# A change to a kernel

A Trainium2 kernel in Tile. Each change is traced through the code before it is run; then its result is given, and at the end why.

## The inputs

From the reference program:

~~~python
kernel_name = 'mk_gps_d1_gnn_r16_3d0857'
~~~

The reference program's inputs, by name, type and shape:

~~~text
x: float32 [3125, 256]
src: int32 [100000]
dst: int32 [100000]
edge_attr_3: float32 [100000, 3]
L0_gnn_W1: float32 [256, 259]
L0_gnn_b1: float32 [256]
L0_gnn_W2: float32 [256, 512]
L0_mix_Wq: float32 [4, 256, 256]
L0_mix_Wk: float32 [4, 256, 256]
L0_mix_Wv: float32 [4, 256, 256]
L0_mix_Wo: float32 [4, 256, 256]
L0_mix_bo: float32 [4, 256]
L0_mix_ln1_g: float32 [4, 256]
L0_mix_ln1_b: float32 [4, 256]
L0_mix_W1: float32 [4, 256, 1024]
L0_mix_b1: float32 [4, 1024]
L0_mix_W2: float32 [4, 1024, 256]
L0_mix_b2: float32 [4, 256]
L0_mix_ln2_g: float32 [4, 256]
L0_mix_ln2_b: float32 [4, 256]
L0_ffn_gate_w: float32 [256, 16]
L0_ffn_gate_b: float32 [16]
L0_ffn_w1: float32 [16, 256, 512]
L0_ffn_b1: float32 [16, 512]
L0_ffn_w2: float32 [16, 512, 256]
L0_ffn_b2: float32 [16, 256]
L0_ffn_gamma: float32 [256]
L0_ffn_beta: float32 [256]
~~~

## The kernel

This version passes the check below. Parts that the changes do not touch are left out, as marked.

~~~python
from contextlib import ExitStack
import concourse.bass as bass
import concourse.tile as tile
from concourse import mybir
from concourse.masks import make_identity
from concourse._compat import with_exitstack
F32 = mybir.dt.float32
I32 = mybir.dt.int32
AF = mybir.ActivationFunctionType
ALU = mybir.AluOpType
AX = mybir.AxisListType
PSUM = bass.MemoryType.PSUM
DRAM = bass.MemoryType.DRAM
N = 3125
D = 256
P = 128
TP = 125
NT = N // TP
KC = D // P
NE = 100000
NCH = (NE + P - 1) // P
G = 8
NG = (NCH + G - 1) // G
NCP = NG * G
# ... lines 25 to 30 left out
HEADS = 8
DH = D // HEADS
FF = 1024
NF = FF // P
BLOCKS = [range(0, 4), range(4, 8), range(8, 12), range(12, 16), range(16, 20), range(20, 23),
          range(23, NT)]
BT = 4
E = 16
K = 2
EF = 512
NEF = EF // P
ST = 2 * P
CAP = -(-N // P) * P
NFE = 4
NFS = 17
NFT = 20
NFX = (K * N + E * (P - 1)) // ST
NSL = E * CAP + (NFX + NFE) * ST
# ... lines 49 to 55 left out
def gps_layer(ctx: ExitStack, tc: tile.TileContext, a, out):
    nc = tc.nc
    def cols(t0, n=1):
        return slice(t0 * TP, (t0 + n) * TP)
    def by_parts(queue, dst, src):
        for p in (slice(0, TP // 16 * 16), slice(TP // 16 * 16, TP)):
            queue.dma_start(dst[p], src[p])
    def by_tile(rows):
        return rows.rearrange("(p t) d -> p t d", t=NT)
    consts = ctx.enter_context(tc.tile_pool(name="consts", bufs=1))
    ident = consts.tile([P, P], F32, name="ident")
    make_identity(nc, ident)
    xm = consts.tile([TP, NT, D], F32, name="xm")
    mv = consts.tile([TP, NT, 2], F32, name="mv")
    rstd = consts.tile([TP, NT], F32, name="rstd")
    def stats(pool, src, t):
        st = pool.tile([TP, 6], F32, tag="bnst", name="bnst", bufs=3)
        nc.vector.bn_stats(st, src)
        nc.vector.bn_aggr(mv[:, t, :], st)
# ... lines 75 to 78 left out
    tables = ctx.enter_context(tc.tile_pool(name="tables", bufs=1, space=DRAM))
    ynodes = tables.tile([N, D], F32, name="ynodes")
    slots = tables.tile([NSL, 3], I32, name="slots")
# ... lines 82 to 88 left out
        for _ in range(3):
# ... lines 90 to 99 left out
    SP = [mybir.EngineType.SP]
    def registers(to, ap, most):
        to.extend(nc.values_load_multi_w_load_instructions(
            ap, engines=SP, min_val=0, max_val=most,
# ... lines 104 to 178 left out
    with ExitStack() as ph:
        big = ph.enter_context(tc.tile_pool(name="big", bufs=1))
        wts = ph.enter_context(tc.tile_pool(name="wts", bufs=1))
        tmp = ph.enter_context(tc.tile_pool(name="tmp", bufs=1))
        edges_only = ph.enter_context(ExitStack())
        edge = edges_only.enter_context(tc.tile_pool(name="edge", bufs=2))
# ... lines 185 to 187 left out
        def mm_tile(name):
            return psum.tile([P, 512], F32, tag="mm", name=name)
# ... lines 190 to 196 left out
        qT = big.tile([P, KC, N], F32, name="qT")
# ... lines 198 to 209 left out
        msum = big.tile([P, KC, D + 1], F32, name="msum")
# ... lines 211 to 214 left out
        slot = edge.tile([P, W], F32, name="slot", bufs=1)
# ... lines 216 to 223 left out
        wt = {}
        def load(l, *names):
            for k in names:
                rows, n = a["mix_" + k].shape[1:]
                wt[k] = wts.tile([P, rows // P, n], F32, tag=k.lower(), name="w" + k.lower())
                nc.sync.dma_start(wt[k], a["mix_" + k][l].rearrange("(c p) n -> p c n", p=P))
# ... lines 230 to 244 left out
        def windows():
            nc.gpsimd.iota(slot, pattern=[[1, W]], base=0, channel_multiplier=0,
                           allow_small_or_imprecise_dtypes=True)
# ... lines 248 to 252 left out
            for s0 in range(0, NS, NG):
                part = least[:, s0:s0 + NG]
# ... lines 255 to 257 left out
                nc.vector.tensor_reduce(lcol[:NG], ps, axis=AX.X, op=ALU.min)
                yield
                ps = mm_tile("base_ps")[:, :NG]
                nc.tensor.transpose(ps, lcol[:NG].to_broadcast([NG, P]), ident[:NG, :NG])
                nc.vector.tensor_copy(part, ps)
            nc.vector.tensor_copy(base_i, least[:1, :])
            nc.vector.tensor_tensor(strips, strips, least[:, :, None].to_broadcast([P, NS, SC]),
# ... lines 265 to 269 left out
            nc.vector.tensor_reduce(most, drel, axis=AX.X, op=ALU.max)
            yield
            ps = mm_tile("most_ps")[:1, :P]
            nc.tensor.transpose(ps, most, ident)
            nc.vector.tensor_reduce(most[:1], ps, axis=AX.X, op=ALU.max)
            nc.vector.tensor_scalar(far_i, most[:1], float(W), None, op0=ALU.is_ge)
        groups_ = {}
        def load_chunk(c):
# ... lines 278 to 283 left out
            if j % (G // 2) == 0:
                gats.append(edge.tile([P, 2, SC, D], F32, name="gat", bufs=6))
            nc.gpsimd.indirect_dma_start(
                out=gats[-1][:, (j // SC) % 2, j % SC, :], out_offset=None, in_=proj,
                in_offset=bass.IndirectOffsetOnAxis(ap=src_i[:, c:c + 1], axis=0))
# ... lines 289 to 294 stand in the diff
                for c in range(KC):
                    nc.tensor.transpose(pt[:, c, :], osb[:, c * P:(c + 1) * P], ident)
# ... lines 297 to 302 stand in the diff
                for i in range(SC):
                    for s in range(S):
                        nc.tensor.matmul(pq[s * W:(s + 1) * W, :], hot[:, s * SC + i, :],
                                         gats[s // 2][:, s % 2, i, :], start=(i == 0), stop=(i == SC - 1))
                osbs[g - 1] = edge.tile([P, D], F32, name="osb")
                nc.scalar.copy(osbs[g - 1], pq)
        def message_step(g):
            if g % 2 == 0:
                bases.extend(nc.values_load_multi_w_load_instructions(
                    base_i[:, g * S:min((g + 2) * S, NS)], engines=[mybir.EngineType.DVE],
                    min_val=0, max_val=N - 1,
                    skip_runtime_bounds_check_because="a dst is a node")[1])
            gats, ea = groups_[g]
            pws = [mm_tile("pw") for _ in range(S)]
# ... lines 317 to 325 left out
            nc.vector.tensor_tensor(hot, slot[:, None, :].to_broadcast([P, G, W]),
                                    drel[:, g * G:(g + 1) * G, None].to_broadcast([P, G, W]),
                                    op=ALU.is_equal)
            groups_[g] = gats, hot
        LEAD = 1.25
        due = [(c / G + 1 / G - LEAD, 0, load_chunk, c) for c in range(NCP)]
        due += [(g, 1, sum_step, g) for g in range(1, NG + 2)]
        due += [(g + 0.5, 2, message_step, g) for g in range(NG)]
        due.sort(key=lambda e: e[:2])
        due.reverse()
        scale = float(DH) ** -0.25
        NB = len(BLOCKS)
        attention = NT * (KC * D + 2 * KC * TP + 3 * KC * P + KC * (D + 1))
        forward = NT * (KC * D + KC * P + NF * KC * TP + NF * D)
        at_end = sum(len(r) * (2 * KC * TP + KC * D + 2 * KC * P + KC * (D + 1)) for r in BLOCKS[-2:])
# ... lines 341 to 346 stand in the diff
            nonlocal place
# ... lines 348 to 354 stand in the diff
                    mark = None
                step(i)
        def fill(kind):
            while due and due[-1][1] in (0, kind):
                _, k, step, i = due.pop()
# ... lines 360 to 365 stand in the diff
            nc.vector.tensor_scalar(dst[:, 1, :], ps[:, 1, :], lnp[:, l, which, 1:2],
                                    lnp[:, l, which + 1, 1:2], op0=ALU.mult, op1=ALU.add)
        def pairs(b):
            r = BLOCKS[b]
            return [(r[q[0]], q[0], len(q)) for q in groups(len(r), 2)]
        st = {}
        stage0 = tmp.tile([P, NF * BT * TP], F32, tag="gT", name="stage0")
        pj0 = tmp.tile([TP, BT, D], F32, tag="xh", name="pj0")
        pjs = [pj0, stage0[:TP, 2 * KC * BT * TP:][:, :BT * D].rearrange("p (i d) -> p i d", d=D)]
        def stage_xn(b):
            r = BLOCKS[b]
            n = len(r)
            for t in r:
                stats(tmp, xm[:, t, :], t)
            rs = tmp.tile([TP, 3, 2, BT], F32, name="rs", bufs=3)
            st["rs", b] = rs
            v = mv[:, r[0]:r[-1] + 1, 1]
            if n < BT:
                nc.vector.memset(rs[:, 0], 1.0)
            nc.vector.tensor_scalar(rs[:, 0, 0, :n], v, EPS, None, op0=ALU.add)
            nc.vector.scalar_tensor_tensor(rs[:, 0, 1, :n], rs[:, 0, 0, :n], EPS, v, op0=ALU.mult, op1=ALU.add)
            nc.vector.tensor_mul(rs[:, 0, 1, :n], rs[:, 0, 1, :n], rs[:, 0, 0, :n])
            rsqrt(rs[:, 1], rs[:, 0], rs[:, 2])
            for i, t in enumerate(r):
                nc.vector.tensor_scalar(xm[:, t, :], xm[:, t, :], mv[:, t, 0:1], rs[:, 1, 0, i:i + 1],
                                        op0=ALU.subtract, op1=ALU.mult)
            nc.vector.tensor_mul(rs[:, 2, 0, :], rs[:, 0, 0, :], rs[:, 1, 1, :])
        def stage_xh1(b):
            for i, t in enumerate(BLOCKS[b]):
                nc.scalar.activation(xh1s[b % 2][:, i, :D], xm[:, t, :], AF.Copy,
                                     scale=st["rs", b][:, 2, 0, i:i + 1])
# ... lines 397 to 405 left out
        def stage_proj(b):
# ... lines 407 to 415 left out
            by_parts(nc.sync, by_tile(proj)[:, r[0]:r[-1] + 1, :], pj[:, :len(r), :])
        def stage_stats(b):
            for t in BLOCKS[b]:
                stats(tmp, xm[:, t, :], t)
        def stage_ln1(b):
            r = BLOCKS[b]
            finish_stats(r)
            xh1 = xh1s[b % 2]
            for i, t in enumerate(r):
                normalize(xh1[:, i, :D], xm[:, t, :], t)
        def stage_t1(l, b):
            hT = tmp.tile([P, KC, BT * TP], F32, tag="hT", name="hT", bufs=2)
            st["hT", b] = hT
            for t0, o, n in pairs(b):
                ps = transposed(xh1s[b % 2][:, o:o + n, :D], n, "hT_ps")
                affine(hT[:, :, cols(o, n)], ps, l, 0)
                worked(n * KC * P, hT[:1, 1, o * TP:o * TP + 1])
        def stage_k(l, b):
            hT, m = st["hT", b], len(BLOCKS[b]) * TP
            old, new = kmax[(b + 1) % 2], kmax[b % 2]
            here = new if b == 0 else tmp.tile([P, KC], F32, name="here", bufs=2)
            pss = []
            for c in range(KC):
                ps = mm_tile("k_ps")[:, :m]
                for h in range(KC):
                    nc.tensor.matmul(ps, wt["Wk"][:, h, c * P:(c + 1) * P], hT[:, h, :m],
                                     start=(h == 0), stop=(h == KC - 1))
                nc.vector.tensor_reduce(here[:, c:c + 1], ps, axis=AX.X, op=ALU.max)
# ... lines 444 to 481 stand in the diff
            st["ek", b] = ek
            for t0, o, n in pairs(b):
                ps = mm_tile("ek_ps")[:TP].rearrange("p (i d) -> p i d", d=D)
                for i in range(n):
                    for c in range(KC):
# ... lines 487 to 500 stand in the diff
                                     start=(i == 0), stop=(i == n - 1))
                if b == 0:
                    nc.vector.tensor_copy(msum[:, c, :], ps)
                else:
# ... lines 505 to 511 stand in the diff
            nc.sync.dma_start(bo, rows_bcast(a["mix_bo"][l], P))
            mean = tmp.tile([P, KC, D], F32, tag="pj", name="mean", bufs=2)
            ksr = tmp.tile([P, KC], F32, name="ksr")
# ... lines 515 to 528 stand in the diff
                    nc.tensor.matmul(ps[:, c, :], wt["Wv"][:, h, c * P:(c + 1) * P],
                                     meanT[:, h, c * P:(c + 1) * P],
# ... lines 531 to 556 stand in the diff
            xh = tmp.tile([TP, BT, D], F32, name="xh")
# ... lines 558 to 563 stand in the diff
            h2T = tmp.tile([P, KC, BT * TP], F32, name="h2T")
            st["h2T", b] = h2T
            for t0, o, n in pairs(b):
                ps = transposed(st["xh", b][:, o:o + n, :], n, "h2T_ps")
                affine(h2T[:, :, cols(o, n)], ps, l, 2)
                worked(n * KC * P, h2T[:1, 1, o * TP:o * TP + 1])
        def stage_f1(l, b, fs=range(NF)):
            m = len(BLOCKS[b]) * TP
            if fs[0] == 0:
                st["gT", b] = tmp.tile([P, NF, BT * TP], F32, name="gT")
            gT = st["gT", b]
            for f in fs:
                ps = mm_tile("f1_ps")[:, :m]
                for c in range(KC):
                    nc.tensor.matmul(ps, wt["W1"][:, c, f * P:(f + 1) * P], st["h2T", b][:, c, :m],
                                     start=(c == 0), stop=(c == KC - 1))
                nc.scalar.activation(gT[:, f, :m], ps, AF.Gelu, bias=ffb[:, l, f:f + 1])
                worked(KC * m, gT[:1, f, :1])
        def stage_f2(l, b, part=slice(None)):
            for t0, o, n in pairs(b)[part]:
                ps = mm_tile("f2_ps")[:TP].rearrange("p (i d) -> p i d", d=D)
                for i in range(n):
                    for f in range(NF):
                        nc.tensor.matmul(ps[:, i, :], st["gT", b][:, f, cols(o + i)], wt["W2"][:, f, :],
                                         start=(f == 0), stop=(f == NF - 1))
                    if i + 1 < n:
                        worked(NF * D)
                xs = xm[:, t0:t0 + n, :]
                nc.vector.tensor_add(xs, xs, ps[:, :n, :])
                worked(NF * D, xm[:1, t0, :1])
        def load_update(b):
            r = BLOCKS[b]
            n = len(r)
            xnT = tmp.tile([P, KC, BT * TP], F32, tag="hT", name="xnT", bufs=2)
            nc.sync.dma_start(xnT[:, :, :n * TP], xnT_d[:, :, cols(r[0], n)])
            hl = tmp.tile([TP, BT, D], F32, tag=("qs", "ek")[b % 2], name="hl")
            ss = tmp.tile([TP, 3, BT], F32, name="ss", bufs=2)
            st["update", b] = xnT, hl, ss
        hNv = hNT[:, :, :N].rearrange("p c (q t) -> p c t q", t=NT)
        def stage_g(b, part=slice(None)):
            xnT, hl, ss = st["update", b]
            for t0, o, n in pairs(b)[part]:
                ps = mm_tile("h_ps")[:TP].rearrange("p (i d) -> p i d", d=D)
                for i in range(n):
                    for c in range(KC):
                        nc.tensor.matmul(ps[:, i, :], xnT[:, c, cols(o + i)], w2x[:, c, :],
                                         start=(c == 0), stop=False)
                    for c in range(KC):
                        nc.tensor.matmul(ps[:, i, :], hNv[:, c, t0 + i, :], w2n[:, c, :],
                                         start=False, stop=(c == KC - 1))
                nc.scalar.activation(hl[:, o:o + n, :], ps[:, :n, :], AF.Relu)
                for i in range(o, o + n):
                    sq = tmp.tile([TP, D], F32, tag="pj", name="sq", bufs=2)
                    nc.vector.scalar_tensor_tensor(sq, hl[:, i, :], 1.0, hl[:, i, :], op0=ALU.mult,
                                                   op1=ALU.mult, accum_out=ss[:, 0, i:i + 1])
        def add_update(b, adder=nc.gpsimd):
            r = BLOCKS[b]
            n = len(r)
            _, hl, ss = st.pop(("update", b))
            xr = tmp.tile([TP, BT, D], F32, tag="ekT", name="xr")
            by_parts(nc.sync, xr[:, :n, :], xv[:, r[0]:r[-1] + 1, :])
            xs = xm[:, r[0]:r[-1] + 1, :]
            adder.tensor_add(xs, xs, xr[:, :n, :])
            nc.vector.tensor_scalar(ss[:, 0, :n], ss[:, 0, :n], 1e-24, None, op0=ALU.max)
            rsqrt(ss[:, 1, :n], ss[:, 0, :n], ss[:, 2, :n])
            for i, t in enumerate(r):
                nc.vector.scalar_tensor_tensor(xm[:, t, :], hl[:, i, :], ss[:, 1, i:i + 1], xm[:, t, :],
                                               op0=ALU.mult, op1=ALU.add)
        mo = b2 = None
        def start_layer(l):
            nonlocal b2
# ... lines 635 to 640 stand in the diff
            prepared = windows()
            stage_xn(0)
            stage_xnT(0)
            stage_xh1(0)
            stage_proj(0)
            stage_xn(1)
            stage_t1(0, 0)
            for b in range(NB):
                stage_k(0, b)
                if b + 2 < NB:
                    stage_xn(b + 2)
                if b < NB - 1:
                    stage_q(0, b)
                else:
                    held = True
                if b > 1:
                    next(prepared, None)
                if b > 0:
                    stage_m(0, b - 1)
                if b + 1 < NB:
                    stage_xnT(b + 1)
                    stage_xh1(b + 1)
                    if b > 1:
                        next(prepared, None)
                    stage_proj(b + 1)
                    stage_t1(0, b + 1)
# ... lines 667 to 673 stand in the diff
                        pass
                    spread = True
# ... lines 676 to 696 stand in the diff
                    if b > 0:
                        stage_t1(l + 1, b - 1)
                    if b + 1 < NB:
                        stage_ln2(b + 1)
                    stage_f2(l, b)
                    stage_stats(b)
                    if b == NB - 1:
                        stage_ln1(b)
                        held = True
                        fill(2)
                    if b > 0:
                        stage_k(l + 1, b - 1)
                    if b + 1 < NB:
                        stage_t2(l, b + 1)
                    if b > 0:
                        stage_q(l + 1, b - 1)
                    if b < NB - 1:
# ... lines 714 to 724 stand in the diff
                step(i)
        def any_order():
            table = dram.tile([ROWS, D], F32, name="table")
            before = edge.tile([P, P], F32, tag="least", name="before", bufs=1)
            spare = edge.tile([P, 1], F32, name="spare", bufs=1)
            nc.vector.memset(before, 1.0)
            nc.gpsimd.affine_select(out=before, in_=before, compare_op=ALU.is_gt, fill=0.0, base=0,
                                    pattern=[[-1, P]], channel_multiplier=1)
            nc.gpsimd.iota(spare, pattern=[[0, 1]], base=N, channel_multiplier=1,
                           allow_small_or_imprecise_dtypes=True)
# ... lines 735 to 737 left out
            def chunk(e0, n):
# ... lines 739 to 767 left out
                pw = mm_tile("pw").rearrange("p (i d) -> p i d", i=2)
# ... lines 769 to 773 left out
                nc.gpsimd.indirect_dma_start(
                    out=table, out_offset=bass.IndirectOffsetOnAxis(ap=idx[:n], axis=0),
                    in_=osb[:n, :], in_offset=None, compute_op=ALU.add)
# ... lines 777 to 779 left out
            for t in range(NT):
                gat = edge.tile([P, G // 2, D], F32, name="gat", bufs=6)
                nc.sync.dma_start(gat[:TP, :1, :], table[t * TP:(t + 1) * TP, None, :])
                nc.vector.tensor_copy(hNT[:, :, cols(t)], transposed(gat[:TP, :1, :], 1, "tab_ps"))
# ... lines 784 to 788 left out
        gates = ph.enter_context(tc.tile_pool(name="gates", bufs=1))
# ... lines 790 to 792 left out
            nc.sync.dma_start(w, a["gnn_W2"][k:k + D].rearrange("(c p) n -> p c n", p=P))
        gw = gates.tile([P, KC, E], F32, name="gw")
        gb = gates.tile([P, E], F32, name="gb")
        beta = gates.tile([P, D], F32, name="beta")
        nc.sync.dma_start(gw, a["ffn_gate_w"].rearrange("(c p) n -> p c n", p=P))
# ... lines 798 to 823 stand in the diff
        whichf = gates.tile([TP, NT, K], F32, name="whichf")
        hot = gates.tile([TP, NT * K, E], F32, name="hot")
        sel = gates.tile([TP, NT, E], F32, name="sel")
        run = gates.tile([TP, NT + 1, E], F32, name="run")
        pos = gates.tile([TP, NT, E], F32, name="pos")
        gate = gates.tile([TP, NT, K], F32, name="gate")
# ... lines 830 to 847 stand in the diff
            by = gates.tile([1, 3, n], F32, name=name + "by")
            some = gates.tile([1, E], F32, name=name + "some")
            nc.vector.tensor_tensor_scan(upto, one[:1], cnt, 0.0, op0=ALU.mult, op1=ALU.add)
            nc.vector.scalar_tensor_tensor(some, upto, -float(ST), slot0, op0=ALU.mult, op1=ALU.add)
            nc.vector.scalar_tensor_tensor(some, cnt, float(ST), some, op0=ALU.mult, op1=ALU.add)
# ... lines 853 to 855 left out
            nc.vector.tensor_tensor(done, upto[:, None, :].to_broadcast([1, n, E]),
                                    tid[:, :n, None].to_broadcast([1, n, E]), op=ALU.is_le)
            nc.vector.tensor_reduce(by[:, 0], done, axis=AX.X, op=ALU.add)
            nc.vector.tensor_mul(done, done, some[:, None, :].to_broadcast([1, n, E]))
            nc.vector.tensor_reduce(by[:, 1], done, axis=AX.X, op=ALU.add)
            nc.vector.scalar_tensor_tensor(by[:, 1], tid[:, :n], float(ST), by[:, 1], op0=ALU.mult, op1=ALU.add)
            nc.vector.tensor_scalar(by[:, 1], by[:, 1], taken[:, :1], None, op0=ALU.add)
            nc.vector.tensor_scalar(by[:, 2], tid[:, :n], upto[:, E - 1:], None, op0=ALU.is_lt)
            nc.vector.tensor_sub(by[:, 1], by[:, 1], spare)
            nc.vector.tensor_mul(by[:, 1], by[:, 1], by[:, 2])
            nc.vector.tensor_add(to[:, 1], by[:, 1], spare)
            nc.vector.tensor_scalar(to[:, 0], by[:, 0], float(E - 1), None, op0=ALU.min)
            return upto
        cnt_i = gates.tile([TP, E], I32, name="cnt_i")
        def tiles_of(name, t, rest):
            cnt = gates.tile([TP, E], F32, name=name)
            nc.vector.tensor_sub(cnt, run[:, t, :], run[:, 0, :])
            nc.vector.tensor_scalar(cnt_i, cnt, float(rest), None, op0=ALU.add)
            nc.vector.tensor_scalar(cnt_i, cnt_i, ST.bit_length() - 1, None, op0=ALU.logical_shift_right)
# ... lines 875 to 890 left out
        e_nodes, e_weights, e_t, e_1, _, e_2 = expert_stages(here_tile, mm_tile, mm_tile)
# ... lines 892 to 907 left out
        def stage_yn(b):
# ... lines 909 to 918 left out
            xs = xm[:, r[0]:r[-1] + 1, :]
# ... lines 920 to 926 left out
        def stage_logits(b):
            r = BLOCKS[b]
            t0, n = r[0], len(r)
# ... lines 930 to 948 left out
            nc.vector.reciprocal(gate[:, tt, 0], gsum[:, tt])
            nc.vector.tensor_mul(gate[:, tt, 1], gate[:, tt, 1], gate[:, tt, 0])
            nc.vector.tensor_copy(rec.bitcast(F32)[:, tt, :, 2], gate[:, tt, :])
        def stage_ranks(b):
            r = BLOCKS[b]
            t0, n = r[0], len(r)
            tt, kk = slice(t0, t0 + n), slice(t0 * K, (t0 + n) * K)
            hk = hot[:, kk, :].rearrange("p (t k) e -> p t k e", k=K)
            ps = mm_tile("rank_ps")[:TP, :2 * BT * E].rearrange("p (b t e) -> p b t e", b=2, e=E)
            nc.tensor.matmul(ps[:, 0, :n, :], earlier, sel[:, tt, :], start=True, stop=True)
            nc.tensor.matmul(ps[:, 1, :n, :], every, sel[:, tt, :], start=True, stop=True)
            for i, t in enumerate(r):
                nc.vector.tensor_add(run[:, t + 1, :], run[:, t, :], ps[:, 1, i, :])
            nc.vector.tensor_add(pos[:, tt, :], run[:, tt, :], ps[:, 0, :n, :])
            mine = gates.tile([TP, BT, K, E], F32, name="mine")
            nc.vector.tensor_mul(mine[:, :n], hk, pos[:, tt, None, :].to_broadcast([TP, n, K, E]))
            nc.vector.tensor_reduce(at_f[:, kk], mine[:, :n].rearrange("p t k e -> p (t k) e"),
                                    axis=AX.X, op=ALU.add)
            nc.vector.tensor_copy(at[:, kk], at_f[:, kk])
            for t in r:
                for k in range(K):
                    i = nc.gpsimd.indirect_dma_start(
                        out=slots, out_offset=bass.IndirectOffsetOnAxis(
                            ap=at[:, t * K + k:t * K + k + 1], axis=0),
                        in_=rec[:, t, k, :], in_offset=None)
                    tc.declare_no_dep(i.ins, group="dispatch", reason="every slot has one node")
                    tc.add_to_no_dep_group("dispatch", i.ins)
        with tc.manual_schedule(engines=in_order - {mybir.EngineType.Pool}):
            start_layer(last)
            load_update(0)
# ... lines 979 to 995 stand in the diff
                    adder = nc.gpsimd if b + 2 < NB else nc.vector
                    stage_ln2(b + 1, adder)
                    add_update(b + 1, adder)
                if b == NB - 2:
                    for x in early:
# ... lines 1001 to 1003 left out
                stage_f1(last, b, range(NF // 2, NF))
                if b + 2 < NB:
                    load_update(b + 2)
                    stage_g(b + 2)
                if b > 0:
                    stage_yT(b - 1)
                stage_f2(last, b, slice(0, 1))
                if b > 0:
                    stage_logits(b - 1)
                if b + 1 < NB:
                    stage_t2(last, b + 1)
                stage_f2(last, b, slice(1, 2))
# ... lines 1016 to 1018 left out
                if b == NB - 3:
                    early_loads(BLOCKS[b][0])
            stage_yn(NB - 1)
            e_t(early[0])
            e_1(early[0])
            stage_yT(NB - 1)
# ... lines 1025 to 1043 left out
        nc.vector.scalar_tensor_tensor(slot0, had, float(ST), slot0, op0=ALU.mult, op1=ALU.add)
# ... lines 1045 to 1047 left out
    with ExitStack() as ph:
        big = ph.enter_context(tc.tile_pool(name="big2", bufs=1))
        wts = ph.enter_context(tc.tile_pool(name="wts2", bufs=4))
        tmp = ph.enter_context(tc.tile_pool(name="tmp2", bufs=2))
        ps_f = ph.enter_context(tc.tile_pool(name="ps_f", bufs=4, space=PSUM))
        psum = ph.enter_context(tc.tile_pool(name="psum2", bufs=4, space=PSUM))
        def mm_tile(name):
            return psum.tile([P, 512], F32, tag="mm", name=name)
# ... lines 1056 to 1058 left out
        which_e, first, rest, loaded = [], [], [], set()
# ... lines 1060 to 1072 left out
        bufs = dict(ids=lambda: tmp.tile([P, 2, 3], I32, name="ids", bufs=9),
                    yg=lambda: wts.tile([P, 2, D], F32, name="yg", bufs=6),
                    ew=lambda: wts.tile([P, EW], F32, name="ew"),
                    ygT=lambda: tmp.tile([P, KC, ST], F32, name="ygT"),
                    hs=lambda: tmp.tile([P, NEF, ST], F32, name="hs"),
                    hb=lambda: tmp.tile([P, EF], F32, name="hb"),
# ... lines 1079 to 1081 left out
        def run_tiles(order):
            with tc.manual_schedule(engines={mybir.EngineType.PE, mybir.EngineType.Activation}):
                m = len(order)
                xs = [load_slots(*o) for o in order[:3]]
# ... lines 1086 to 1113 left out
        more = [nc.values_load(more_i[:, i:i + 1], min_val=0, max_val=1,
# ... lines 1115 to 1131 left out
        def sums(r):
            for q in groups(len(r), 2):
                t0, m = r[q[0]], len(q)
# ... lines 1135 to 1160 left out
        with tc.manual_schedule(engines={mybir.EngineType.PE, mybir.EngineType.Activation, mybir.EngineType.DVE}):
            last = None
            for r in parts:
# ... lines 1164 to 1168 left out
                last = r, tt
            stored(*last)
def device_arrays(inputs):
    import numpy as np
    i = {k: np.asarray(v) for k, v in inputs.items()}
    fill = NCP * P - NE
# ... lines 1175 to 1215 left out
~~~

## The check

Each version is built for the chip and then run in the instruction-level simulator with its race detector on. The run must end, and the outputs must be finite and agree with the reference within bounds. A version can fail by a data race, a semaphore race, a deadlock, NaN or inf, wrong values, a read of memory that it has not written, or a refusal by the build. The simulator fills memory that was never written with NaN and refuses most reads of bytes that still belong to an earlier tile. Tile gives a tile its slot at its first write; tiles of one tag take their slots in the order in which the code first writes them, while other ready work may be reordered; a deadlock over slots is found when the kernel is built. The race detector takes semaphore waits and drains, with what follows from them, as order. Queue order serves between TensorE's matmuls and transposes, except in the row-tile case below; on another engine it does not order a compute instruction's write after an earlier compute instruction's read, whatever the distance. It also counts as data races, when nothing orders them, two engines on one PSUM bank and 32-partition quadrant, reads included; two matmuls from different row tiles of one tiling mode into one bank and quadrant; and two Pool instructions in which different Q7 cores both read or both write the same 16 partitions, the cores being counted from each operand's start partition. A wait on an engine's compute instruction covers its earlier compute instructions. Most reads of SBUF or PSUM bytes last written under another tensor's name are refused, padding included.

## Change 1, to the kernel above

~~~diff
--- before.py
+++ after.py
@@ -289,6 +289,9 @@
         bases = []
         osbs = {}
         def sum_step(g):
+            sum_win(g)
+            sum_pq(g)
+        def sum_win(g):
             if g >= 2:
                 osb = osbs.pop(g - 2)
                 pt = mm_tile("win_ps")[:, :KC * P].rearrange("p (c m) -> p c m", c=KC)
@@ -297,6 +300,7 @@
                 for s in range(S):
                     win = hNT[:, :, bass.ds(bases[(g - 2) * S + s], W)]
                     nc.vector.tensor_add(win, win, pt[:, :, s * W:(s + 1) * W])
+        def sum_pq(g):
             if 1 <= g <= NG:
                 gats, hot = groups_.pop(g - 1)
                 pq = ps_s.tile([P, D], F32, name="pq")
@@ -341,6 +345,7 @@
         total = (DEPTH - 1) * (attention + forward) - (DEPTH - 1) * (at_end + BT * KC * D)
         place = -LEAD
         held = False
+        only_loads = False
         spread = False
         tick = tmp.tile([1, 1], F32, name="tick")
         def worked(columns, mark=None):
@@ -348,7 +353,7 @@
             if not spread or held:
                 return
             place += columns * (NG + 1 + LEAD) / total
-            while due and due[-1][0] <= place:
+            while due and due[-1][0] <= place and not (only_loads and due[-1][1]):
                 _, kind, step, i = due.pop()
                 if kind == 0 and mark is not None:
                     nc.gpsimd.tensor_copy(tick, mark)
@@ -360,6 +365,14 @@
                 step(i)
                 if k == kind:
                     return
+        def fill_win():
+            while due and due[-1][1] in (0, 1):
+                _, k, step, i = due.pop()
+                if k == 1:
+                    sum_win(i)
+                    return lambda: sum_pq(i)
+                step(i)
+            return lambda: None
         def affine(dst, ps, l, which):
             nc.scalar.activation(dst[:, 0, :], ps[:, 0, :], AF.Identity,
                                  scale=lnp[:, l, which, 0:1], bias=lnp[:, l, which + 1, 0:1])
@@ -444,38 +457,48 @@
                 pss.append(ps)
             if b > 0:
                 nc.vector.tensor_max(new, here, old)
-                alpha = tmp.tile([P, KC], F32, name="alpha", bufs=2)
-                st["alpha", b] = alpha
-                nc.vector.tensor_sub(alpha, old, new)
-                nc.scalar.activation(alpha, alpha, AF.Exp, scale=scale)
             neg = tmp.tile([P, KC], F32, name="neg", bufs=2)
             nc.vector.tensor_scalar(neg, new, -scale, None, op0=ALU.mult)
             ekT = tmp.tile([P, KC, BT * TP], F32, name="ekT")
             st["ekT", b] = ekT
             for c in range(KC):
                 nc.scalar.activation(ekT[:, c, :m], pss[c], AF.Exp, scale=scale, bias=neg[:, c:c + 1])
+            if b > 0:
+                alpha = tmp.tile([P, KC], F32, name="alpha", bufs=2)
+                st["alpha", b] = alpha
+                nc.vector.tensor_sub(alpha, old, new)
+                nc.scalar.activation(alpha, alpha, AF.Exp, scale=scale)
             worked(2 * KC * m, neg[:1, :1])
+        def q_products(b, pair):
+            t0, o, n = pair
+            ps = mm_tile("q_ps")[:TP].rearrange("p (i d) -> p i d", d=D)
+            for i in range(n):
+                for c in range(KC):
+                    nc.tensor.matmul(ps[:, i, :], st["hT", b][:, c, cols(o + i)], wt["Wq"][:, c, :],
+                                     start=(c == 0), stop=(c == KC - 1))
+            return ps
+        def q_exp(b, pair, ps):
+            t0, o, n = pair
+            qs = st["qs", b]
+            qv = ps[:, :n, :].rearrange("p i (h d) -> p (i h) d", d=DH)
+            qf = qs[:, o:o + n, :].rearrange("p i (h d) -> p (i h) d", d=DH)
+            qm = tmp.tile([TP, 2 * HEADS], F32, name="qm", bufs=2)[:, :n * HEADS]
+            nc.vector.tensor_reduce(qm, qv, axis=AX.X, op=ALU.max)
+            nc.vector.tensor_sub(qf, qv, qm[:, :, None].to_broadcast([TP, n * HEADS, DH]))
+            nc.scalar.activation(qs[:, o:o + n, :], qs[:, o:o + n, :], AF.Exp, scale=scale)
+            return qf, qm
+        def q_shares(pair, qf):
+            n = pair[2]
+            qr = tmp.tile([TP, 2 * HEADS], F32, name="qr", bufs=2)[:, :n * HEADS]
+            nc.vector.tensor_reduce(qr, qf, axis=AX.X, op=ALU.add)
+            nc.vector.reciprocal(qr, qr)
+            nc.vector.tensor_mul(qf, qf, qr[:, :, None].to_broadcast([TP, n * HEADS, DH]))
         def stage_q(l, b):
-            hT = st["hT", b]
-            qs = tmp.tile([TP, BT, D], F32, name="qs")
-            st["qs", b] = qs
-            for t0, o, n in pairs(b):
-                ps = mm_tile("q_ps")[:TP].rearrange("p (i d) -> p i d", d=D)
-                for i in range(n):
-                    for c in range(KC):
-                        nc.tensor.matmul(ps[:, i, :], hT[:, c, cols(o + i)], wt["Wq"][:, c, :],
-                                         start=(c == 0), stop=(c == KC - 1))
-                qv = ps[:, :n, :].rearrange("p i (h d) -> p (i h) d", d=DH)
-                qf = qs[:, o:o + n, :].rearrange("p i (h d) -> p (i h) d", d=DH)
-                qm = tmp.tile([TP, 2 * HEADS], F32, name="qm", bufs=2)[:, :n * HEADS]
-                qr = tmp.tile([TP, 2 * HEADS], F32, name="qr", bufs=2)[:, :n * HEADS]
-                nc.vector.tensor_reduce(qm, qv, axis=AX.X, op=ALU.max)
-                nc.vector.tensor_sub(qf, qv, qm[:, :, None].to_broadcast([TP, n * HEADS, DH]))
-                nc.scalar.activation(qs[:, o:o + n, :], qs[:, o:o + n, :], AF.Exp, scale=scale)
-                nc.vector.tensor_reduce(qr, qf, axis=AX.X, op=ALU.add)
-                nc.vector.reciprocal(qr, qr)
-                nc.vector.tensor_mul(qf, qf, qr[:, :, None].to_broadcast([TP, n * HEADS, DH]))
-                worked(n * KC * D, qm[:1, :1])
+            st["qs", b] = tmp.tile([TP, BT, D], F32, name="qs")
+            for pair in pairs(b):
+                qf, qm = q_exp(b, pair, q_products(b, pair))
+                q_shares(pair, qf)
+                worked(pair[2] * KC * D, qm[:1, :1])
         def stage_ek(l, b):
             ekT, r = st["ekT", b], BLOCKS[b]
             ek = tmp.tile([TP, BT, D], F32, name="ek")
@@ -487,14 +510,14 @@
                         nc.tensor.transpose(ps[:, i, c * P:(c + 1) * P], ekT[:, c, cols(o + i)], ident)
                 nc.scalar.copy(ek[:, o:o + n, :], ps[:, :n, :])
                 worked(n * KC * P, ek[:1, o, :1])
-        def stage_qT(l, b):
-            for t0, o, n in pairs(b):
+        def stage_qT(l, b, part=slice(None)):
+            for t0, o, n in pairs(b)[part]:
                 ps = transposed(st["qs", b][:, o:o + n, :], n, "qT_ps")
                 nc.scalar.copy(qT[:, :, cols(t0, n)], ps)
                 worked(n * KC * P, qT[:1, 0, t0 * TP:t0 * TP + 1])
-        def stage_m(l, b):
+        def stage_m(l, b, cs=range(KC)):
             n = len(BLOCKS[b])
-            for c in range(KC):
+            for c in cs:
                 ps = mm_tile("m_ps")[:, :D + 1]
                 for i in range(n):
                     nc.tensor.matmul(ps, st["ek", b][:, i, c * P:(c + 1) * P], xh1s[b % 2][:, i, :],
@@ -505,7 +528,7 @@
                     nc.vector.scalar_tensor_tensor(msum[:, c, :], msum[:, c, :],
                                                    st["alpha", b][:, c:c + 1], ps,
                                                    op0=ALU.mult, op1=ALU.add)
-            worked(n * KC * (D + 1), msum[:1, 0, :1])
+            worked(n * len(cs) * (D + 1), msum[:1, cs[0], :1])
         def context(l, between):
             nonlocal mo
             bo = tmp.tile([P, D], F32, name="bo")
@@ -515,14 +538,18 @@
             nc.vector.reciprocal(ksr, msum[:, :, D])
             for c in range(KC):
                 nc.vector.tensor_scalar(mean[:, c, :], msum[:, c, :D], ksr[:, c:c + 1], None, op0=ALU.mult)
-            between[0]()
+            b = NB - 1
+            pair, = pairs(b)
+            st["qs", b] = tmp.tile([TP, BT, D], F32, name="qs")
+            q_ps = q_products(b, pair)
             ps = mm_tile("meanT_ps").rearrange("p (h m) -> p h m", h=KC)
             for h in range(KC):
                 for c in range(KC):
                     nc.tensor.transpose(ps[:, h, c * P:(c + 1) * P], mean[:, c, h * P:(h + 1) * P], ident)
             meanT = tmp.tile([P, KC, D], F32, tag="pj", name="meanT", bufs=2)
             affine(meanT, ps, l, 0)
-            between[1]()
+            qf, _ = q_exp(b, pair, q_ps)
+            between[0]()
             ps = mm_tile("ctx_ps")[:, :D].rearrange("p (c m) -> p c m", c=KC)
             for c in range(KC):
                 for h in range(KC):
@@ -531,26 +558,33 @@
                                      start=(h == 0), stop=(h == KC - 1))
             ctxT = tmp.tile([P, KC, P], F32, name="ctxT")
             nc.vector.tensor_mul(ctxT, ps, bmask[:, None, :].to_broadcast([P, KC, P]))
-            between[2]()
+            q_shares(pair, qf)
+            between[1]()
             ps = mm_tile("mo_ps").rearrange("p (c d) -> p c d", c=KC)
             mo = tmp.tile([P, KC, D], F32, name="mo")
             for c in range(KC):
                 nc.tensor.matmul(ps[:, c, :], ctxT[:, c, :], wt["Wo"][:, c, :], start=True, stop=True)
             nc.vector.scalar_tensor_tensor(mo, bo[:, None, :].to_broadcast([P, KC, D]), 1.0 / HEADS, ps,
                                            op0=ALU.mult, op1=ALU.add)
-            between[3]()
+            between[2]()
+        def y_products(pair):
+            t0, o, n = pair
+            ps = mm_tile("y_ps")[:TP].rearrange("p (i d) -> p i d", d=D)
+            for i in range(n):
+                for c in range(KC):
+                    nc.tensor.matmul(ps[:, i, :], qT[:, c, cols(t0 + i)], mo[:, c, :],
+                                     start=(c == 0), stop=(c == KC - 1))
+            return pair, ps
+        def y_added(pair, ps):
+            t0, o, n = pair
+            xs = xm[:, t0:t0 + n, :]
+            nc.vector.tensor_add(xs, xs, ps[:, :n, :])
+            for t in range(t0, t0 + n):
+                stats(tmp, xm[:, t, :], t)
+            worked(n * KC * D, xm[:1, t0, :1])
         def stage_y(l, b):
-            for t0, o, n in pairs(b):
-                ps = mm_tile("y_ps")[:TP].rearrange("p (i d) -> p i d", d=D)
-                for i in range(n):
-                    for c in range(KC):
-                        nc.tensor.matmul(ps[:, i, :], qT[:, c, cols(t0 + i)], mo[:, c, :],
-                                         start=(c == 0), stop=(c == KC - 1))
-                xs = xm[:, t0:t0 + n, :]
-                nc.vector.tensor_add(xs, xs, ps[:, :n, :])
-                for t in range(t0, t0 + n):
-                    stats(tmp, xm[:, t, :], t)
-                worked(n * KC * D, xm[:1, t0, :1])
+            for pair in pairs(b):
+                y_added(*y_products(pair))
         def stage_ln2(b, adder=nc.gpsimd):
             r = BLOCKS[b]
             finish_stats(r)
@@ -558,6 +592,10 @@
             st["xh", b] = xh
             for i, t in enumerate(r):
                 normalize(xh[:, i, :], xm[:, t, :], t)
+            if adder is not None:
+                add_b2(b, adder)
+        def add_b2(b, adder=nc.gpsimd):
+            r = BLOCKS[b]
             xs = xm[:, r[0]:r[-1] + 1, :]
             adder.tensor_add(xs, xs, b2[:TP, None, :].to_broadcast([TP, len(r), D]))
         def stage_t2(l, b):
@@ -635,6 +673,7 @@
             load(l, "Wo", "W1", "W2")
             b2 = tmp.tile([P, D], F32, name="b2")
             nc.sync.dma_start(b2, rows_bcast(a["mix_b2"][l], P))
+        rest = None
         in_order = {mybir.EngineType.PE, mybir.EngineType.Activation, mybir.EngineType.Pool}
         last = DEPTH - 1
         with tc.manual_schedule(engines=in_order):
@@ -667,7 +706,7 @@
                 if b > 1:
                     next(prepared, None)
                 stage_ek(0, b)
-                if b < NB - 1:
+                if b < NB - 2:
                     stage_qT(0, b)
                 if b == NB - 2:
                     for _ in prepared:
@@ -676,21 +715,35 @@
             stage_m(0, NB - 1)
             for l in range(last):
                 start_layer(l)
-                more = (lambda kind: None) if l == 0 else fill
-                context(l, [lambda: stage_q(l, NB - 1), lambda: more(1), lambda: None, lambda: more(2)])
-                load(l + 1, "Wk", "Wq", "Wv")
-                stage_y(l, 0)
-                held = False
-                stage_ln2(0)
-                stage_y(l, 1)
-                stage_qT(l, NB - 1)
-                stage_t2(l, 0)
+                with tc.manual_schedule(engines={mybir.EngineType.DVE}):
+                    if l == 0:
+                        context(l, [lambda: stage_qT(l, NB - 2, slice(0, 1)),
+                                    lambda: stage_qT(l, NB - 2, slice(1, 2)), lambda: None])
+                    else:
+                        context(l, [lambda: None, lambda: None, rest])
+                    load(l + 1, "Wk", "Wq", "Wv")
+                    (y00, y01), (y10, y11), (y20, y21) = [pairs(b) for b in range(3)]
+                    y_added(*y_products(y00))
+                    held, only_loads = False, True
+                    y_added(*y_products(y01))
+                    stage_ln2(0, None)
+                    y10, y11 = y_products(y10), y_products(y11)
+                    stage_qT(l, NB - 1)
+                    y20 = y_products(y20)
+                    y_added(*y10)
+                    stage_t2(l, 0)
+                    y21 = y_products(y21)
+                    for y in (y11, y20, y21):
+                        y_added(*y)
+                    only_loads = False
                 for b in range(NB):
                     stage_f1(l, b)
+                    if b == 0:
+                        add_b2(b)
                     if b > 1:
                         stage_ek(l + 1, b - 2)
                         stage_qT(l + 1, b - 2)
-                    if 0 < b < NB - 1:
+                    if 1 < b < NB - 1:
                         stage_y(l, b + 1)
                     if b > 1:
                         stage_m(l + 1, b - 2)
@@ -714,11 +767,14 @@
                         stage_ln1(b)
                 stage_ek(l + 1, NB - 2)
                 stage_t1(l + 1, NB - 1)
-                stage_m(l + 1, NB - 2)
+                stage_m(l + 1, NB - 2, [0])
                 stage_k(l + 1, NB - 1)
+                stage_m(l + 1, NB - 2, [1])
                 stage_qT(l + 1, NB - 2)
                 stage_ek(l + 1, NB - 1)
-                fill(1)
+                rest = fill_win()
+                if l + 1 == last:
+                    rest()
                 stage_m(l + 1, NB - 1)
             while due:
                 _, _, step, i = due.pop()
@@ -798,26 +854,11 @@
         nc.sync.dma_start(gb, rows_bcast(a["ffn_gate_b"], P))
         nc.sync.dma_start(beta, rows_bcast(a["ffn_beta"], P))
         none = gates.tile([TP, BT, D], F32, tag="yb", name="none", bufs=2)
-        nc.gpsimd.memset(none, 0.0)
-        for r in BLOCKS[-3:]:
-            by_parts(nc.sync, by_tile(ynodes)[:, r[0]:r[-1] + 1, :], none[:, :len(r), :])
         unused = gates.tile([P, NSL // P, 3], I32, name="unused")
-        nc.gpsimd.memset(unused, 0)
-        nc.gpsimd.iota(unused[:, :, 1], pattern=[[1, NSL // P]], base=K * N, channel_multiplier=NSL // P)
-        nc.sync.dma_start(slots.rearrange("(p j) c -> p j c", p=P), unused)
         rec = gates.tile([TP, NT, K, 3], I32, name="rec")
-        for k in range(K):
-            nc.gpsimd.iota(rec[:, :, k, 0], pattern=[[1, NT]], base=0, channel_multiplier=NT)
-            nc.gpsimd.iota(rec[:, :, k, 1], pattern=[[1, NT]], base=k * N, channel_multiplier=NT)
         eid = gates.tile([TP, E], F32, name="eid")
-        nc.gpsimd.iota(eid, pattern=[[1, E]], base=0, channel_multiplier=0,
-                       allow_small_or_imprecise_dtypes=True)
         earlier = gates.tile([TP, TP], F32, name="earlier")
-        nc.vector.memset(earlier, 1.0)
-        nc.gpsimd.affine_select(out=earlier, in_=earlier, compare_op=ALU.is_gt, fill=0.0, base=0,
-                                pattern=[[1, TP]], channel_multiplier=-1)
         every = gates.tile([TP, TP], F32, name="every")
-        nc.vector.memset(every, 1.0)
         lg = gates.tile([TP, NT, E], F32, name="lg")
         top = gates.tile([TP, NT, 8], F32, name="top")
         which = gates.tile([TP, NT, 8], mybir.dt.uint32, name="which")
@@ -830,18 +871,34 @@
         gsum = gates.tile([TP, NT], F32, name="gsum")
         at_f = gates.tile([TP, NT * K], F32, name="at_f")
         at = gates.tile([TP, NT * K], I32, name="at")
-        nc.vector.tensor_scalar(run[:, 0, :], eid, float(CAP), None, op0=ALU.mult)
         tid = gates.tile([1, NFX], F32, name="tid")
         spare = gates.tile([1, NFX + NFE], F32, name="spare")
         one = gates.tile([TP, E], F32, name="one")
-        nc.gpsimd.iota(tid, pattern=[[1, NFX]], base=0, channel_multiplier=0,
-                       allow_small_or_imprecise_dtypes=True)
-        nc.gpsimd.iota(spare, pattern=[[ST, NFX + NFE]], base=E * CAP, channel_multiplier=0,
-                       allow_small_or_imprecise_dtypes=True)
-        nc.vector.memset(one, 1.0)
         slot0 = gates.tile([1, E], F32, name="slot0")
-        nc.vector.tensor_scalar(slot0, eid[:1], float(CAP), None, op0=ALU.mult)
         taken = gates.tile([1, E], F32, name="taken")
+        def prepare():
+            nc.gpsimd.memset(none, 0.0)
+            for r in BLOCKS[-3:]:
+                by_parts(nc.sync, by_tile(ynodes)[:, r[0]:r[-1] + 1, :], none[:, :len(r), :])
+            nc.gpsimd.memset(unused, 0)
+            nc.gpsimd.iota(unused[:, :, 1], pattern=[[1, NSL // P]], base=K * N, channel_multiplier=NSL // P)
+            nc.sync.dma_start(slots.rearrange("(p j) c -> p j c", p=P), unused)
+            for k in range(K):
+                nc.gpsimd.iota(rec[:, :, k, 0], pattern=[[1, NT]], base=0, channel_multiplier=NT)
+                nc.gpsimd.iota(rec[:, :, k, 1], pattern=[[1, NT]], base=k * N, channel_multiplier=NT)
+            nc.gpsimd.iota(eid, pattern=[[1, E]], base=0, channel_multiplier=0,
+                           allow_small_or_imprecise_dtypes=True)
+            nc.vector.memset(earlier, 1.0)
+            nc.gpsimd.affine_select(out=earlier, in_=earlier, compare_op=ALU.is_gt, fill=0.0, base=0,
+                                    pattern=[[1, TP]], channel_multiplier=-1)
+            nc.vector.memset(every, 1.0)
+            nc.vector.tensor_scalar(run[:, 0, :], eid, float(CAP), None, op0=ALU.mult)
+            nc.gpsimd.iota(tid, pattern=[[1, NFX]], base=0, channel_multiplier=0,
+                           allow_small_or_imprecise_dtypes=True)
+            nc.gpsimd.iota(spare, pattern=[[ST, NFX + NFE]], base=E * CAP, channel_multiplier=0,
+                           allow_small_or_imprecise_dtypes=True)
+            nc.vector.memset(one, 1.0)
+            nc.vector.tensor_scalar(slot0, eid[:1], float(CAP), None, op0=ALU.mult)
         def list_tiles(to, name, n, cnt, slot0, spare):
             upto = gates.tile([1, E], F32, name=name + "upto")
             done = gates.tile([1, n, E], F32, name=name + "done")
@@ -979,17 +1036,25 @@
             load_update(1)
             def worked(columns, mark=None):
                 pass
-            context(last, [lambda: stage_q(last, NB - 1), lambda: stage_g(0, slice(0, 1)),
-                           lambda: stage_g(0, slice(1, 2)), lambda: stage_g(1, slice(0, 1))])
-            stage_y(last, 0)
-            stage_qT(last, NB - 1)
-            stage_ln2(0)
-            add_update(0)
-            stage_g(1, slice(1, 2))
-            stage_t2(last, 0)
-            stage_y(last, 1)
+            with tc.manual_schedule(engines={mybir.EngineType.DVE}):
+                context(last, [lambda: stage_g(0, slice(0, 1)), lambda: stage_g(0, slice(1, 2)),
+                               lambda: stage_g(1, slice(0, 1))])
+                stage_y(last, 0)
+                stage_qT(last, NB - 1)
+                stage_ln2(0, None)
+                stage_g(1, slice(1, 2))
+                y1 = [y_products(pair) for pair in pairs(1)]
+                stage_t2(last, 0)
+                for y in y1:
+                    y_added(*y)
             for b in range(NB):
                 stage_f1(last, b, range(0, NF // 2))
+                if b == 0:
+                    with tc.manual_schedule(engines={mybir.EngineType.Pool}):
+                        nc.gpsimd.tensor_copy(tick, st["gT", 0][:1, 2, :1])
+                        prepare()
+                        add_b2(0)
+                        add_update(0)
                 if 0 < b < NB - 1:
                     stage_y(last, b + 1)
                 if b + 1 < NB:
~~~

### Trace

1. Hunks in order.
 - `sum_step` splits into `sum_win` (PSUM tag `mm`, `hNT`) and `sum_pq` (`pq`, `osb`).
 - `only_loads` limits `worked`; `fill_win` returns a deferred `sum_pq`.
 - `stage_k`: the `alpha` block moves behind the `ekT` exps.
 - `stage_q` splits into `q_products`, `q_exp` and `q_shares` (tags `qs`, `qm`, `qr`, `mm`).
 - `stage_qT` and `stage_m` take parts; the argument of `worked` scales with `len(cs)`.
 - `context` makes the last block's `qs` tile itself and spreads its three pieces around `meanT`, `ctx_ps` and the `between` calls, now three.
 - `stage_y` splits into `y_products` and `y_added`; `stage_ln2` splits off `add_b2`.
 - `rest` is new; `stage_qT(0, NB - 2)` is delayed into `context(0)`.
 - The layer loop puts DVE under `manual_schedule`; `stage_m(.., NB - 2)` is halved around `stage_k`.
 - The gates setup moves into `prepare()`, on Pool, DVE and DMA.
 - The last layer puts `context`, `stage_g`, `stage_y`, `stage_qT`, `stage_ln2` and `stage_t2` under a DVE `manual_schedule`; `prepare`, `add_b2(0)` and `add_update(0)` follow `stage_f1`.

2. `fill_win` and `rest`. With g = 5, `sum_win(5)` pops `osbs[3]` and adds into `hNT`; `sum_pq(5)` later pops `groups_[4]` and writes `osbs[4]`. Does anything need `osbs[4]` before the deferred half runs? The next `sum_win` to read it is g = 6, reached by a later `worked`, by `fill_win` or by `while due`. `held` is True until after `context`, whose `between[2]` is `rest`. For the last layer `if l + 1 == last: rest()` runs it at once, ahead of `while due`. The closure's `i` is local to one `fill_win` call. This closes on those lines.

3. `stage_k`. `alpha` reads `old` and `new`, and `tensor_max` writes only `new`. For b = 1, `old = kmax[0]` and `new = kmax[1]`; neither changes between the old and the new place. The first reader of `alpha` is `stage_m`, later. Values are unchanged.

4. `stage_m` halves. `stage_m(l + 1, NB - 2, [0])` runs before `stage_k(l + 1, NB - 1)`, and `[1]` after it. `alpha` has bufs=2, so NB - 2 and NB - 1 coexist. `ek` and `xh1s[b % 2]` of NB - 2 are not rewritten by `stage_k`. The next `stage_ek(l + 1, NB - 1)` stands after both halves. Closed.

5. `context` at l = 0. `tmp` has `bufs=1`, and the `qs` tile carries no bufs argument, so tag `qs` has one slot. NB is 7. The tile of block 5 is still to be read by `stage_qT(0, 5, slice(0, 1))` in `between[0]` and `slice(1, 2)` in `between[1]`, but `q_exp` for block 6 comes first and its `tensor_sub` first writes the new tile.
 Does that lock up? DVE stops at `tensor_sub` until the transposes of block 5 are done. Block 5 is `range(20, 23)`, three tiles, hence two pairs. PE's order is `q_products`, the `meanT` transposes, the first qT pair, the ctx matmuls and the second qT pair. `meanT` is written by `affine`, whose DVE half stands ahead of `q_exp` and whose ACT half stands ahead of the exp. So PE reaches the second pair if banks remain. Held then are `q_ps`, the first qT tile (its ACT copy is behind the exp), `ctx_ps` and the second qT tile: four `mm` tiles. The number of `mm` buffers is left out. No dependency between the instructions themselves comes back to `tensor_sub`, so this place closes apart from the unprinted bank count.

6. `context` for the last layer. First the tags. `load_update(0)` makes `hl = tmp.tile([TP, BT, D], F32, tag=("qs", "ek")[b % 2], name="hl")`; for b = 0 the tag is `qs`, which has one slot. A tile takes its slot at its first write. That write for `hl` is `nc.scalar.activation(hl[:, o:o + n, :], ps[:, :n, :], AF.Relu)` in `stage_g(0, slice(0, 1))`, called as `between[0]`. The new `context` writes `qs` of block 6 in `q_exp`, ahead of `between[0]`. So the order of first writes on the single slot is `qs` of block 6, then `hl` of block 0.

7. When is `qs` of block 6 released? Its later accessors are `q_shares` (`tensor_reduce(qr, qf ...)` and `tensor_mul(qf, qf, ...)`, DVE), which stands after `between[0]`, and `stage_qT(last, NB - 1)` (PE), which stands after `stage_y(last, 0)`. `hl` cannot be written before these.

8. The DVE order of that stretch, under `with tc.manual_schedule(engines={mybir.EngineType.DVE})`: `reciprocal(ksr)`, two writes of `mean`, the affine half, the `qm` reduce, the `qf` subtraction, then from `stage_g(0, slice(0, 1))` two instructions `nc.vector.scalar_tensor_tensor(sq, hl[:, i, :], 1.0, hl[:, i, :], ..., accum_out=ss[:, 0, i:i + 1])` for i = 0 and 1, then `tensor_mul(ctxT)`, then the three DVE instructions of `q_shares`.
 The first `sq` reads `hl[:, 0, :]` and needs the Relu. The Relu needs the slot. The slot needs `q_shares` and the transposes after it. `q_shares` stands behind `sq` on DVE. The chain is sq, Relu, release of `qs`, `tensor_mul(qf)`, DVE order, sq: a cycle.

9. Could something cut the cycle? Another slot would: `qs` and `hl` have no bufs argument and the pool has one. An `hl` written before `qs` would: the only write of `hl` is in `stage_g`, after `q_exp`. A reordered DVE would: the old code had DVE outside its schedule sets (`in_order - {Pool}` is PE and Activation), so `sq` could wait while `ctxT`, the shares of q and the y adds ran, and PE reached `stage_qT(last, NB - 1)`. The new block takes that away. Whether the inner set is added to or replaces the outer one does not matter, since DVE alone closes the cycle. A second path exists too: `ctxT` is also behind `sq`, so `mo`, `stage_y` and `stage_qT` on PE never come.

10. Remaining places. `y_products` for pairs of blocks 1 and 2 holds several `mm` banks ahead of their adds, a further bank pressure whose limit is not printed. `prepare()` writes `eid`, `run[:, 0]`, `earlier` and `every` before the first printed readers in `stage_logits` and `stage_ranks`, which start at b > 0. The `tick` copy reads `gT[:1, 2, :1]`; `range(0, NF // 2)` is f = 0 to 3, so row 2 is written. `add_b2(0)` comes after `stage_ln2(0, None)` has read `xm`, before `stage_f2`; only the order of float additions shifts.

11. Weighing. Steps 6 to 8 give a cycle that needs no particular timing: one slot of tag `qs`, and a fixed DVE order with the reader of the later tile ahead of the last DVE user of the earlier one. Slot cycles are found at the build, ahead of any run. The bank pressure of steps 5 and 10 is only possible and would be of the same kind. The forecast is a deadlock over the `qs` slot in the last layer's `context`.

Verdict before the run: it deadlocks (chance of passing: 5 in 100).

### Result

The version deadlocked.

~~~text
DeadlockException: Deadlock detected!
Tile xr_14357 (needed by I-14358, InstDMACopy from kernel.py::62) is waiting for a slot of tag 'ekT' of pool 'tmp' (bufs=1); all of that tag's slots are held by xr_14318.
Tile hl_14082 (needed by I-14124, InstActivation from kernel.py::652) is waiting for a slot of tag 'qs' of pool 'tmp' (bufs=1); all of that tag's slots are held by qs_14097.
Tile xnT_14604 (needed by I-14605, InstDMACopy from kernel.py::636) is waiting for a slot of tag 'hT' of pool 'tmp' (bufs=2); all of that tag's slots are held by xnT_14084, xnT_14393.
If the tiles on a line above must be live at the same time, raise bufs= for their tag or give some of them another tag.
  line 1277, in kernel: with tile.TileContext(nc) as tc:
~~~

## Trying a fix

Steps 6 to 8 found this: hl_14082, block 0's `hl`, waits for the only `qs` slot, held by qs_14097, block 6's `qs`. The first `hl` needs another slot: `ek` is free after `stage_m(l + 1, NB - 1)`. Block 1 takes `qs`, after `q_shares` and `mo`.

~~~diff
--- before.py
+++ after.py
@@ -635,5 +635,5 @@
             xnT = tmp.tile([P, KC, BT * TP], F32, tag="hT", name="xnT", bufs=2)
             nc.sync.dma_start(xnT[:, :, :n * TP], xnT_d[:, :, cols(r[0], n)])
-            hl = tmp.tile([TP, BT, D], F32, tag=("qs", "ek")[b % 2], name="hl")
+            hl = tmp.tile([TP, BT, D], F32, tag=("qs", "ek")[(b + (b < 2)) % 2], name="hl")
             ss = tmp.tile([TP, 3, BT], F32, name="ss", bufs=2)
             st["update", b] = xnT, hl, ss
~~~

Block 0's Relu no longer waits for `qs`, so DVE reaches `ctxT`, `q_shares` and `mo`. Block 1's Relu waits only for block 6's transposes; until then `h_ps`, two `y_ps` and `qT_ps` need four `mm` banks, as many as step 5 counts. Block 2's `hl` follows block 1's on `qs`, after `add_update(1)`. Left-out lines and a fault hidden in `prepare()` remain the risk; passing is likelier than not. Chance of passing: 77 in 100.

The patched version passed the check.

The pass confirms that the `qs` cycle is gone and that no second fault stood behind it in this check; the patched version was not run on a chip. The patch cures the fault and keeps the change's DVE order. Among the waits that it changes, block 1's `hl` now waits for block 6's `qs`, and block 2's waits for `add_update(1)` to finish with block 1's. No other printed place needs mending.

## Why change 1 failed

The rule comes from the message and the code: a wait for a slot closes into a cycle when the holder's remaining users are ordered behind a reader of the waiting tile. Before the change `stage_q` also stood ahead of `stage_g` on this one-slot tag, with the shares of q in it. DVE was outside the manual order there, so `ctxT` and `mo`, which stand behind `sq` in the code, could go ahead of it while it waited.

On a chip. The build stops while the instructions are being ordered, so no program exists and nothing reaches a chip.

The trace in hindsight. Steps 6 to 8 decided it, and step 9 correctly named what had protected the kernel before the change. Step 10 is false in "only the order of float additions shifts": `b2` is added after the y sum and before `stage_f2` in both versions, and in the last layer before `add_update(0)` too, so that order stands. The `mm` bank doubts of steps 5 and 10 rested on a left-out buffer count. The message lists no `mm` wait, and the patched version keeps the order of the first `context` and builds, so the bank pressure is no deadlock there. The patched version also keeps the order of the last layer's `context` and `y_products`, and passes with it.

To carry over. When a change fixes an engine's order over code that shares a one-slot tag, list the tag's tiles by first write, and check that no access of the later tile stands on that engine before a remaining user of the earlier one, or before work that such a user on any engine waits for.
